# A change to a kernel

A Trainium2 kernel in Tile. Each change is traced through the code before it is run; then its result is given, and at the end why.

## The inputs

From the reference program:

~~~python
kernel_name = 'mk_seq_preln_d1_jaxref_r4_4589a2'
~~~

The reference program's inputs, by name, type and shape:

~~~text
L0_attn_hidden_states: float32 [4, 512, 512]
L0_attn_Wq: float32 [512, 1024]
L0_attn_Wk: float32 [512, 1024]
L0_attn_Wv: float32 [512, 2048]
L0_attn_Wg: float32 [512, 2048]
L0_attn_Ws: float32 [512, 1024]
L0_attn_Wo: float32 [2048, 512]
L0_attn_g_norm_weight: float32 [128]
L0_ffn_gate_w: float32 [512, 1536]
L0_ffn_up_w: float32 [512, 1536]
L0_ffn_down_w: float32 [1536, 512]
L0_ffn_gate_scale: float32 [1536]
L0_ffn_up_scale: float32 [1536]
L0_ffn_down_scale: float32 [512]
~~~

## The kernel

This version passes the check below.

~~~python
from contextlib import ExitStack
import concourse.bass as bass
import concourse.tile as tile
from concourse import mybir
from concourse._compat import with_exitstack
from concourse.masks import make_identity
F32 = mybir.dt.float32
F32R = mybir.dt.float32r
I32 = mybir.dt.int32
AF = mybir.ActivationFunctionType
ALU = mybir.AluOpType
AX = mybir.AxisListType
P = 128
EPS = 1e-5
@with_exitstack
def kernel_body(
    ctx: ExitStack,
    tc: tile.TileContext,
    x: bass.AP,
    Wq: bass.AP,
    Wk: bass.AP,
    Wv: bass.AP,
    Wg: bass.AP,
    Ws: bass.AP,
    Wo: bass.AP,
    g_norm: bass.AP,
    gate_w: bass.AP,
    up_w: bass.AP,
    down_w: bass.AP,
    gate_scale: bass.AP,
    up_scale: bass.AP,
    down_scale: bass.AP,
    out: bass.AP,
):
    nc = tc.nc
    B, T, D = x.shape
    DK = M = 64
    DV = 128
    H = Wq.shape[1] // DK
    FF = gate_w.shape[1]
    NT = T // P
    KC = D // P
    HG = 2
    NG = H // HG
    HM = HG * M
    HV = HG * DV
    NFC = FF // P
    QSCALE = DK ** -0.5
    const = ctx.enter_context(tc.tile_pool(name="const", bufs=1))
    resid = ctx.enter_context(tc.tile_pool(name="resid", bufs=1))
    wpool = ctx.enter_context(tc.tile_pool(name="wpool", bufs=2))
    one = ctx.enter_context(tc.tile_pool(name="one", bufs=1))
    two = ctx.enter_context(tc.tile_pool(name="two", bufs=2))
    dram = ctx.enter_context(tc.tile_pool(name="dram", bufs=1, space=bass.MemoryType.DRAM))
    ps = ctx.enter_context(tc.tile_pool(name="ps", bufs=2, space=bass.MemoryType.PSUM))
    ps1 = ctx.enter_context(tc.tile_pool(name="ps1", bufs=1, space=bass.MemoryType.PSUM))
    x1 = [resid.tile([P, NT, D], F32, tag=f"x1_{b}", name=f"x1_{b}") for b in range(B)]
    def load_x(b, split):
        src = x[b].rearrange("(n p) d -> p n d", p=P)
        if split:
            for n in range(NT):
                (nc.scalar if n % 2 else nc.sync).dma_start(x1[b][:, n, :], src[:, n, :])
        else:
            nc.sync.dma_start(x1[b], src)
    WCOLS = 3 * KC * HM + 2 * KC * HV + HG * D
    def cut(w, start, chunks, width):
        return w[:, start : start + chunks * width].rearrange("p (c n) -> p c n", c=chunks)
    def load_attn_weights(g):
        w = wpool.tile([P, WCOLS], F32, tag="w", name=f"wa_{g}")
        v, at = {}, 0
        for nm, src, width in (("s", Ws, HM), ("k", Wk, HM), ("q", Wq, HM), ("v", Wv, HV), ("g", Wg, HV)):
            v[nm] = cut(w, at, KC, width)
            at += KC * width
            nc.sync.dma_start(
                v[nm], src[:, g * width : (g + 1) * width].rearrange("(c p) n -> p c n", p=P)
            )
        v["o"] = cut(w, at, HG, D)
        nc.sync.dma_start(v["o"], Wo[g * HV : (g + 1) * HV, :].rearrange("(c p) n -> p c n", p=P))
        return v
    rounded = [
        dram.tile([P, 3, D], F32, tag=f"rounded_{c}", name=f"rounded_{c}") for c in range(NFC)
    ]
    CH = 3
    HOMES = (
        [("st", "kT", "qT"), ("e", "kn", "okT"), ("eT", "ok", "rzT")],
        [("v", "wT"), ("sg", "a0"), ("og", "a1")],
    )
    fw = {}
    def load_ffn_buffer(c0):
        w = wpool.tile([P, CH, 3, D], F32R, tag="w", name=f"wf_{c0}")
        for k in range(CH):
            nc.sync.dma_start(w[:, k].bitcast(F32), rounded[c0 + k])
            fw[c0 + k] = tuple(w[:, k, m, :] for m in range(3))
    def load_ffn_homes(c0, homes):
        for c, tags in enumerate(homes, c0):
            parts = []
            for tag in tags:
                n = 2 if len(tags) == 2 and not parts else 1
                m = len(parts)
                w = one.tile([P, n, D], F32R, tag=tag, name=f"wf_{c}_{m}")
                nc.sync.dma_start(w.bitcast(F32), rounded[c][:, m : m + n, :])
                parts += [w[:, i, :] for i in range(n)]
            fw[c] = tuple(parts)
    aw = {}
    load_x(0, True)
    aw[0] = load_attn_weights(0)
    for b in range(1, B):
        load_x(b, False)
    aw[1] = load_attn_weights(1)
    ident = const.tile([P, P], F32, tag="ident", name="ident")
    make_identity(nc, ident)
    tri = const.tile([P, P], F32, tag="tri", name="tri")
    nc.gpsimd.memset(tri, 1.0)
    nc.gpsimd.affine_select(
        out=tri,
        in_=tri,
        compare_op=ALU.is_ge,
        fill=0.0,
        base=0,
        pattern=[[1, P]],
        channel_multiplier=-1,
    )
    mhalf = const.tile([P, NT * HG], F32, tag="mhalf", name="mhalf")
    nc.gpsimd.memset(mhalf, -0.5)
    dsc = const.tile([P, D], F32, tag="dsc", name="dsc")
    NS = 2 * NFC + 1
    srow = const.tile([NS, P], F32, tag="srow", name="srow")
    scol = const.tile([P, NS], F32, tag="scol", name="scol")
    gwh = const.tile([P, 1], F32, tag="gwh", name="gwh")
    def load_scales():
        nc.gpsimd.dma_start(dsc, down_scale.partition_broadcast(P))
        nc.gpsimd.dma_start(srow[0:NFC, :], gate_scale.rearrange("(c p) -> c p", p=P))
        nc.gpsimd.dma_start(srow[NFC : 2 * NFC, :], up_scale.rearrange("(c p) -> c p", p=P))
        nc.gpsimd.dma_start(srow[2 * NFC : NS, :], g_norm.rearrange("(c p) -> c p", p=P))
    def scale_columns():
        pt = ps.tile([P, 512], F32, tag="tr", name="ps_scol")
        nc.tensor.transpose(pt[:, :NS], srow, ident[:NS, :NS])
        nc.vector.tensor_copy(scol, pt[:, :NS])
        nc.vector.tensor_scalar_mul(gwh, scol[:, 2 * NFC : NS], 0.5)
    xnT = [None] * B
    xlo = [None] * B
    def layernorm_T(b, which):
        src = x1[b]
        split = which == 2
        dst = resid.tile([P, KC, T], F32R if split else F32, tag=f"xnT_{b}", name=f"xnT{which}_{b}")
        low = resid.tile([P, KC, T], F32R, tag=f"xlo_{b}", name=f"xlo_{b}") if split else None
        stats = two.tile([P, NT, 6], F32, tag="stats", name=f"stats{which}_{b}")
        mv = two.tile([P, NT, 2], F32, tag="mv", name=f"mv{which}_{b}")
        rstd = two.tile([P, NT], F32, tag="rstd", name=f"rstd{which}_{b}")
        parts = [slice(n, n + 1) for n in range(NT)] if (b, which) == (0, 1) else [slice(0, NT)]
        def measure(part):
            for n in range(NT)[part]:
                nc.vector.bn_stats(stats[:, n, :], src[:, n, :])
                nc.vector.bn_aggr(mv[:, n, :], stats[:, n, :])
            nc.vector.tensor_scalar_add(rstd[:, part], mv[:, part, 1], EPS)
            nc.gpsimd.tensor_tensor(rstd[:, part], rstd[:, part], mhalf[:, part], ALU.pow)
        xn = {}
        def normalise(n):
            if n < len(parts):
                measure(parts[n])
            if 0 < n <= NT:
                n -= 1
                xn[n] = two.tile([P, D], F32, tag="xn", name=f"xn{which}_{b}_{n}")
                nc.vector.tensor_scalar(
                    xn[n], src[:, n, :], mv[:, n, 0:1], rstd[:, n : n + 1], ALU.subtract, ALU.mult
                )
        def step(n):
            pt = ps.tile([P, KC, P], F32, tag="tr", name=f"ps_xn{which}_{b}_{n}")
            for c in range(KC):
                nc.tensor.transpose(pt[:, c, :], xn[n][:, c * P : (c + 1) * P], ident)
            normalise(n + 3)
            cols = slice(n * P, (n + 1) * P)
            nc.scalar.copy(dst[:, :, cols], pt)
            if split:
                nc.vector.tensor_tensor(
                    low[:, :, cols], pt, dst[:, :, cols].bitcast(F32), ALU.subtract
                )
        for n in range(3):
            normalise(n)
        xnT[b], xlo[b] = dst, low
        return [lambda n=n: step(n) for n in range(NT)]
    steps = []
    def next_step():
        if steps:
            steps.pop(0)()
    def project_T(w, b, col0, name):
        pp = ps.tile([P, T], F32, tag="proj", name=name)
        for c in range(KC):
            nc.tensor.matmul(
                pp, w[:, c, col0 : col0 + P], xnT[b][:, c, :], start=(c == 0), stop=(c == KC - 1)
            )
        return pp
    def project_block(pp, w, b, half, r):
        n = 2 * half + r
        for c in range(KC):
            nc.tensor.matmul(
                pp[:, r, :],
                xnT[b][:, c, n * P : (n + 1) * P],
                w[:, c, :],
                start=(c == 0),
                stop=(c == KC - 1),
            )
    def transpose_4(src, name):
        pt = ps.tile([P, NT, P], F32, tag="tr", name=name)
        for n in range(NT):
            s = src[:, n, :] if len(src.shape) == 3 else src[:, n * P : (n + 1) * P]
            nc.tensor.transpose(pt[:, n, :], s, ident)
        return pt
    def diagonal_blocks(lT, rT, name):
        pa = [ps.tile([P, NT, P], F32, tag="att", name=f"ps_{name}_{h}") for h in range(HG)]
        for n in range(NT):
            cols = slice(n * P, (n + 1) * P)
            for h in range(HG):
                rows = slice(h * M, (h + 1) * M)
                nc.tensor.matmul(pa[h][:, n, :], lT[rows, cols], rT[rows, cols], start=True, stop=True)
        blocks = []
        for h in range(HG):
            a = one.tile([P, NT, P], F32, tag=f"a{h}", name=f"{name}_{h}")
            nc.vector.tensor_tensor(a, pa[h], tri.unsqueeze(1).to_broadcast([P, NT, P]), ALU.mult)
            blocks.append(a)
        return blocks
    def add_up(state, pt):
        nc.vector.tensor_copy(state[:, 0, :], pt[:, 0, :])
        for n in range(1, NT - 1):
            nc.vector.tensor_tensor(state[:, n, :], pt[:, n, :], state[:, n - 1, :], ALU.add)
    def states(left, right, width, name):
        pt = ps.tile([P, NT - 1, width], F32, tag="tr", name=name)
        for n in range(NT - 1):
            for h in range(HG):
                nc.tensor.matmul(
                    pt[h * M : (h + 1) * M, n, :],
                    left[:, n, h * M : (h + 1) * M],
                    right[:, n, h * width : (h + 1) * width],
                    start=True,
                    stop=True,
                )
        return pt
    NH = NT * HG
    LAST = f"{NG - 1}_{B - 1}"
    def attention_unit(g, b, before, beside):
        u = f"{g}_{b}"
        w = aw[g]
        pp = project_T(w["s"], b, 0, f"ps_s_{u}")
        st = one.tile([P, T], F32, tag="st", name=f"st_{u}")
        nc.vector.tensor_scalar(st, pp, 32.0, -32.0, ALU.min, ALU.max)
        eT = one.tile([P, T], F32, tag="eT", name=f"eT_{u}")
        nc.scalar.activation(eT, st, AF.Exp)
        pp = project_T(w["k"], b, 0, f"ps_k_{u}")
        kT = one.tile([P, T], F32, tag="kT", name=f"kT_{u}")
        nc.scalar.copy(kT, pp)
        rzT = one.tile([P, T], F32, tag="rzT", name=f"rzT_{u}")
        nc.vector.tensor_tensor_scan(rzT, eT, eT, 0.0, ALU.add, ALU.max)
        nc.vector.reciprocal(rzT, rzT)
        pp = project_T(w["q"], b, 0, f"ps_q_{u}")
        qT = one.tile([P, T], F32, tag="qT", name=f"qT_{u}")
        nc.scalar.mul(qT, pp, QSCALE)
        pt = transpose_4(eT, f"ps_e_{u}")
        e = one.tile([P, NT, HM], F32, tag="e", name=f"e_{u}")
        nc.vector.tensor_copy(e, pt)
        pt = transpose_4(kT, f"ps_kn_{u}")
        kn = one.tile([P, NT, HM], F32, tag="kn", name=f"kn_{u}")
        nc.scalar.copy(kn, pt)
        v = one.tile([P, NT, HV], F32, tag="v", name=f"v_{u}")
        pp = ps.tile([P, 2, HV], F32, tag="proj", name=f"ps_v_{u}_0")
        project_block(pp, w["v"], b, 0, 0)
        project_block(pp, w["v"], b, 0, 1)
        nc.scalar.copy(v[:, 0:2, :], pp)
        pt = states(kn, e, M, f"ps_sk_{u}")
        sk = one.tile([P, NT - 1, M], F32, tag="sk", name=f"sk_{u}")
        for work in beside:
            work()
        add_up(sk, pt)
        a = diagonal_blocks(kT, qT, f"a_{u}")
        pp = ps.tile([P, 2, HV], F32, tag="proj", name=f"ps_v_{u}_1")
        project_block(pp, w["v"], b, 1, 0)
        project_block(pp, w["v"], b, 1, 1)
        nc.scalar.copy(v[:, 2:4, :], pp)
        next_step()
        if before is not None:
            oT = one.tile([P, HG, T], F32, tag="oT", name=f"oT_{u}")
            transpose_output(oT, *before, 0)
        pok = ps1.tile([P, T], F32, tag="acc", name=f"ps_ok_{u}")
        for n in range(1, NT):
            cols = slice(n * P, (n + 1) * P)
            for h in range(HG):
                rows = slice(h * M, (h + 1) * M)
                nc.tensor.matmul(
                    pok[rows, cols], sk[rows, n - 1, :], qT[rows, cols], start=(n == 1), stop=False
                )
        for n in range(NT):
            for h in range(HG):
                rows = slice(h * M, (h + 1) * M)
                nc.tensor.matmul(
                    pok[rows, n * P : (n + 1) * P],
                    e[:, n, rows],
                    a[h][:, n, :],
                    start=False,
                    stop=(n == NT - 1),
                )
        okT = one.tile([P, T], F32, tag="okT", name=f"okT_{u}")
        nc.vector.tensor_tensor(okT, pok, rzT, ALU.mult)
        psv = states(e, v, DV, f"ps_sv_{u}")
        sv = one.tile([P, NT - 1, DV], F32, tag="sv", name=f"sv_{u}")
        add_up(sv, psv)
        next_step()
        sg = one.tile([P, NT, HV], F32, tag="sg", name=f"sg_{u}")
        def gate(half, pp):
            th = two.tile([P, 2, HV], F32, tag="ez", name=f"th_{u}_{half}")
            nc.scalar.activation(th, pp, AF.Tanh, scale=0.5)
            nc.vector.scalar_tensor_tensor(
                sg[:, 2 * half : 2 * half + 2, :], th, 1.0, pp, ALU.add, ALU.mult
            )
        pg = [ps.tile([P, 2, HV], F32, tag="proj", name=f"ps_g_{u}_{half}") for half in range(2)]
        project_block(pg[0], w["g"], b, 0, 0)
        pt = transpose_4(okT, f"ps_okn_{u}").rearrange("p n (h m) -> p (n h) m", m=M)
        mx = two.tile([P, NH], F32, tag="mx", name=f"mx_{u}")
        nc.vector.tensor_reduce(mx, pt, AX.X, ALU.max)
        ok = one.tile([P, NH, M], F32, tag="ok", name=f"ok_{u}")
        nc.vector.tensor_tensor(ok, pt, mx.unsqueeze(2).to_broadcast([P, NH, M]), ALU.subtract)
        nc.scalar.activation(ok, ok, AF.Exp)
        sm = two.tile([P, NH], F32, tag="sm", name=f"sm_{u}")
        nc.vector.tensor_reduce(sm, ok, AX.X, ALU.add)
        nc.vector.scalar_tensor_tensor(sm, sm, EPS, sm, ALU.mult, ALU.mult)
        project_block(pg[0], w["g"], b, 0, 1)
        gate(0, pg[0])
        if before is not None:
            transpose_output(oT, *before, 1)
        project_block(pg[1], w["g"], b, 1, 0)
        pt = transpose_4(ok.rearrange("p (n h) m -> p n (h m)", h=HG), f"ps_w_{u}")
        wT = one.tile([P, T], F32, tag="wT", name=f"wT_{u}")
        nc.vector.tensor_tensor(wT, pt.rearrange("p n t -> p (n t)"), rzT, ALU.mult)
        project_block(pg[1], w["g"], b, 1, 1)
        gate(1, pg[1])
        bb = diagonal_blocks(eT, wT, f"b_{u}")
        next_step()
        if before is not None:
            project_output(before[0], before[1], oT)
        else:
            next_step()
        po = ps1.tile([P, HG, NT, DV], F32, tag="acc", name=f"ps_ov_{u}")
        for n in range(1, NT):
            for h in range(HG):
                rows = slice(h * M, (h + 1) * M)
                nc.tensor.matmul(
                    po[:, h, n, :],
                    wT[rows, n * P : (n + 1) * P],
                    sv[rows, n - 1, :],
                    start=(n == 1),
                    stop=False,
                )
        for h in range(HG):
            for n in range(NT):
                nc.tensor.matmul(
                    po[:, h, n, :],
                    bb[h][:, n, :],
                    v[:, n, h * DV : (h + 1) * DV],
                    start=False,
                    stop=(n == NT - 1),
                )
        og = one.tile([P, HG, NT, DV], F32, tag="og", name=f"og_{u}")
        for h in range(HG):
            nc.scalar.activation(og[:, h], po[:, h], AF.Square)
        rs = two.tile([P, HG, NT], F32, tag="rs", name=f"rs_{u}")
        nc.vector.tensor_reduce(rs, og, AX.X, ALU.add)
        nc.vector.scalar_tensor_tensor(
            rs, rs, 1.0 / DV, sm.rearrange("p (n h) -> p h n", h=HG), ALU.mult, ALU.add
        )
        nc.gpsimd.tensor_tensor(rs, rs, mhalf.rearrange("p (h n) -> p h n", h=HG), ALU.pow)
        nc.vector.tensor_tensor(og, po, rs.unsqueeze(3).to_broadcast([P, HG, NT, DV]), ALU.mult)
        nc.gpsimd.tensor_tensor(og, og, sg.rearrange("p n (h v) -> p h n v", h=HG), ALU.mult)
        return g, b, og
    def transpose_output(oT, g, b, og, h):
        pt = transpose_4(og[:, h], f"ps_oT_{g}_{b}_{h}")
        nc.scalar.activation(oT[:, h, :], pt.rearrange("p n t -> p (n t)"), AF.Copy, scale=gwh)
    def project_output(g, b, oT):
        u = f"{g}_{b}"
        for n in range(NT):
            pp = ps.tile([P, D], F32, tag="proj", name=f"ps_o_{u}_{n}")
            for h in range(HG):
                nc.tensor.matmul(
                    pp,
                    oT[:, h, n * P : (n + 1) * P],
                    aw[g]["o"][:, h, :],
                    start=(h == 0),
                    stop=(h == HG - 1),
                )
            nc.vector.tensor_tensor(x1[b][:, n, :], x1[b][:, n, :], pp, ALU.add)
            if n == 1 and u != LAST:
                next_step()
        if b == B - 1:
            if g + 2 < NG:
                aw[g + 2] = load_attn_weights(g + 2)
            else:
                load_ffn_buffer((g + 2 - NG) * 2 * CH)
    QMAX = 464.0
    BIG = 3.0e38
    to_round = [(c, m) for c in range(NFC) for m in range(3)]
    staged = []
    def stage():
        if to_round:
            c, m = to_round.pop(0)
            cols = slice(c * P, (c + 1) * P)
            w = two.tile([P, D], F32, tag="qw", name=f"qw_{c}_{m}")
            if m < 2:
                src = (gate_w, up_w)[m][:, cols].rearrange("(c p) n -> p c n", p=P)
                nc.sync.dma_start(w.rearrange("p (c n) -> p c n", n=P), src)
            else:
                nc.sync.dma_start(w, down_w[cols, :])
            staged.append((c, m, w))
    def quantize():
        if not staged:
            return
        c, m, w = staged.pop(0)
        stage()
        a = one.tile([P, D], F32, tag="qa", name=f"qa_{c}_{m}")
        t = one.tile([P, D], F32, tag="qt", name=f"qt_{c}_{m}")
        nc.vector.tensor_scalar(t.bitcast(I32), w.bitcast(I32), 0x7FFFFFFF, None, ALU.bitwise_and)
        nc.vector.tensor_scalar(a.bitcast(I32), w.bitcast(I32), 0x7F800000, None, ALU.bitwise_and)
        nc.vector.tensor_scalar(t, t, QMAX, BIG, ALU.is_gt, ALU.mult)
        nc.vector.scalar_tensor_tensor(a, a, 2.0 ** -6, t, ALU.max, ALU.max)
        nc.vector.scalar_tensor_tensor(t, a, 1.5 * 2.0 ** 20, w, ALU.mult, ALU.add)
        q = one.tile([P, D], F32, tag="qq", name=f"qq_{c}_{m}")
        nc.vector.scalar_tensor_tensor(q, a, -1.5 * 2.0 ** 20, t, ALU.mult, ALU.add)
        nc.sync.dma_start(rounded[c][:, m, :], q)
    def project_split(w, b, name):
        pp = ps.tile([P, T], F32, tag="proj", name=name)
        for c in range(KC):
            for x in (xnT[b], xlo[b]):
                nc.tensor.matmul(
                    pp,
                    w[:, c * P : (c + 1) * P],
                    x[:, c, :],
                    start=(c == 0 and x is xnT[b]),
                    stop=(c == KC - 1 and x is xlo[b]),
                )
        return pp
    def ffn_hidden(b, c):
        u = f"{b}_{c}"
        gs = scol[:, c : c + 1]
        us = scol[:, NFC + c : NFC + c + 1]
        pg = project_split(fw[c][0], b, f"ps_fg_{u}")
        act = two.tile([P, T], F32, tag="ez", name=f"act_{u}")
        nc.scalar.activation(act, pg, AF.Silu, scale=gs)
        pu = project_split(fw[c][1], b, f"ps_fu_{u}")
        h = two.tile([P, T], F32, tag="h", name=f"h_{u}")
        nc.vector.scalar_tensor_tensor(h, pu, us, act, ALU.mult, ALU.mult)
        hi = two.tile([P, T], F32R, tag="qw", name=f"hi_{u}")
        nc.scalar.copy(hi, h)
        lo = one.tile([P, T], F32R, tag=("qa", "qt")[c % 2], name=f"lo_{u}")
        nc.vector.tensor_tensor(lo, h, hi.bitcast(F32), ALU.subtract)
        return hi, lo
    def ffn_down(b, c, parts, sums):
        def end(n):
            y = two.tile([P, D], F32, tag="xn", name=f"y_{b}_{n}")
            nc.vector.tensor_tensor(y, sums[n], dsc, ALU.mult)
            add = nc.vector if b == B - 1 and n % 2 else nc.gpsimd
            add.tensor_tensor(x1[b][:, n, :], x1[b][:, n, :], y, ALU.add)
            nc.sync.dma_start(out[b, n * P : (n + 1) * P, :], x1[b][:, n, :])
        for n in (2, 3, 0, 1):
            for k in range(2):
                nc.tensor.matmul(
                    sums[n],
                    parts[k][:, n * P : (n + 1) * P],
                    fw[c][2],
                    start=(c == 0 and k == 0),
                    stop=(c == NFC - 1 and k == 1),
                )
            if c == NFC - 1 and n > 1:
                end(n)
        if c == NFC - 1:
            for n in range(2):
                end(n)
    EVERY = {
        mybir.EngineType.PE,
        mybir.EngineType.DVE,
        mybir.EngineType.Activation,
        mybir.EngineType.Pool,
        mybir.EngineType.SP,
    }
    with tc.manual_schedule(engines=EVERY):
        for step in layernorm_T(0, 1):
            step()
        before = None
        for g in range(NG):
            for b in range(B):
                beside = []
                if g == 0 and b + 1 < B:
                    beside = [lambda: steps.extend(layernorm_T(b + 1, 1))]
                    if b == 0:
                        beside.append(load_scales)
                elif g == NG - 1 and b >= 2:
                    beside = [lambda: steps.extend(layernorm_T(b - 2, 2))]
                elif 0 < g < NG - 1:
                    beside = [quantize] * (2 if b % 2 else 1)
                if (g, b) == (0, B - 1):
                    beside = [stage]
                before = attention_unit(g, b, before, beside)
                if before[:2] == (0, 0):
                    scale_columns()
        assert not to_round and not staged
        prev = None
        for b in range(B):
            for c in range(NFC):
                h = ffn_hidden(b, c)
                if (b, c) == (0, 0):
                    load_ffn_homes(CH, HOMES[0])
                if (b, c) == (0, 1):
                    steps += layernorm_T(B - 2, 2)
                    oT = one.tile([P, HG, T], F32, tag="oT", name="oT_last")
                    for head in range(HG):
                        transpose_output(oT, *before, head)
                if (b, c) == (0, 2):
                    project_output(before[0], before[1], oT)
                    load_ffn_homes(3 * CH, HOMES[1])
                if (b, c) == (0, 6):
                    steps += layernorm_T(B - 1, 2)
                if prev is not None:
                    pb, pc, parts = prev
                    if pc == 0:
                        acc = ps1.tile([P, 2, D], F32, tag="acc", name=f"ps_fd_{pb}")
                        sums = [acc[:, n, :] for n in range(2)]
                        sums += [
                            ps.tile([P, D], F32, tag="att", name=f"ps_fe_{pb}_{n}") for n in range(2)
                        ]
                    ffn_down(pb, pc, parts, sums)
                if b == 0 and c > 1:
                    next_step()
                prev = (b, c, h)
        ffn_down(*prev, sums)
_INS = [
    "L0_attn_hidden_states",
    "L0_attn_Wq",
    "L0_attn_Wk",
    "L0_attn_Wv",
    "L0_attn_Wg",
    "L0_attn_Ws",
    "L0_attn_Wo",
    "L0_attn_g_norm_weight",
    "L0_ffn_gate_w",
    "L0_ffn_up_w",
    "L0_ffn_down_w",
    "L0_ffn_gate_scale",
    "L0_ffn_up_scale",
    "L0_ffn_down_scale",
]
_OUTS = [((4, 512, 512), "float32")]
def kernel(**inputs):
    import numpy as _np
    import concourse.bacc as _bacc
    import concourse.tile as _tile
    from concourse import mybir as _mybir
    from concourse.bass_utils import run_bass_kernel_spmd as _run
    nc = _bacc.Bacc("TRN2", target_bir_lowering=False, num_devices=1)
    arrays, args = {}, []
    for name in _INS:
        a = _np.ascontiguousarray(inputs[name])
        arrays[f"in_{name}_dram"] = a
        args.append(nc.dram_tensor(f"in_{name}_dram", a.shape, _mybir.dt.from_np(a.dtype), kind="ExternalInput").ap())
    for i, (shape, dtype) in enumerate(_OUTS):
        dt = _mybir.dt.from_np(_np.dtype(dtype))
        args.append(nc.dram_tensor(f"out_{i}_dram", shape, dt, kind="ExternalOutput").ap())
    with _tile.TileContext(nc) as tc:
        kernel_body(tc, *args)
    r = _run(nc, [arrays], core_ids=[0])
    got = tuple(r.results[0][f"out_{i}_dram"] for i in range(len(_OUTS)))
    return got[0]
~~~

## The check

Each version is built for the chip and then run in the instruction-level simulator with its race detector on. The run must end, and the outputs must be finite and agree with the reference within bounds. A version can fail by a data race, a semaphore race, a deadlock, NaN or inf, wrong values, a read of memory that it has not written, or a refusal by the build. The simulator fills memory that was never written with NaN and refuses most reads of bytes that still belong to an earlier tile. Tile gives a tile its slot at its first write; tiles of one tag take their slots in the order in which the code first writes them, while other ready work may be reordered; a deadlock over slots is found when the kernel is built.

## Change 1, to the kernel above

~~~diff
--- before.py
+++ after.py
@@ -83,7 +83,7 @@
     CH = 3
     HOMES = (
         [("st", "kT", "qT"), ("e", "kn", "okT"), ("eT", "ok", "rzT")],
-        [("v", "wT"), ("sg", "a0"), ("og", "a1")],
+        [("v", "wT"), ("oT", "a0"), ("og", "a1")],
     )
     fw = {}
     def load_ffn_buffer(c0):
@@ -183,9 +183,10 @@
     def next_step():
         if steps:
             steps.pop(0)()
-    def project_T(w, b, col0, name):
-        pp = ps.tile([P, T], F32, tag="proj", name=name)
-        for c in range(KC):
+    def project_T(w, b, col0, name, pp=None, chunks=None):
+        if pp is None:
+            pp = ps.tile([P, T], F32, tag="proj", name=name)
+        for c in chunks or range(KC):
             nc.tensor.matmul(
                 pp, w[:, c, col0 : col0 + P], xnT[b][:, c, :], start=(c == 0), stop=(c == KC - 1)
             )
@@ -303,15 +304,13 @@
         sv = one.tile([P, NT - 1, DV], F32, tag="sv", name=f"sv_{u}")
         add_up(sv, psv)
         next_step()
-        sg = one.tile([P, NT, HV], F32, tag="sg", name=f"sg_{u}")
-        def gate(half, pp):
-            th = two.tile([P, 2, HV], F32, tag="ez", name=f"th_{u}_{half}")
+        sg = []
+        def gate(h, pp):
+            th = two.tile([P, T], F32, tag="ez", name=f"th_{u}_{h}")
             nc.scalar.activation(th, pp, AF.Tanh, scale=0.5)
-            nc.vector.scalar_tensor_tensor(
-                sg[:, 2 * half : 2 * half + 2, :], th, 1.0, pp, ALU.add, ALU.mult
-            )
-        pg = [ps.tile([P, 2, HV], F32, tag="proj", name=f"ps_g_{u}_{half}") for half in range(2)]
-        project_block(pg[0], w["g"], b, 0, 0)
+            sg.append(one.tile([P, T], F32, tag=f"sg{h}", name=f"sg_{u}_{h}"))
+            nc.vector.scalar_tensor_tensor(sg[h], th, 1.0, pp, ALU.add, ALU.mult)
+        pg = project_T(w["g"], b, 0, f"ps_g_{u}_0", None, (0, 1))
         pt = transpose_4(okT, f"ps_okn_{u}").rearrange("p n (h m) -> p (n h) m", m=M)
         mx = two.tile([P, NH], F32, tag="mx", name=f"mx_{u}")
         nc.vector.tensor_reduce(mx, pt, AX.X, ALU.max)
@@ -321,16 +320,16 @@
         sm = two.tile([P, NH], F32, tag="sm", name=f"sm_{u}")
         nc.vector.tensor_reduce(sm, ok, AX.X, ALU.add)
         nc.vector.scalar_tensor_tensor(sm, sm, EPS, sm, ALU.mult, ALU.mult)
-        project_block(pg[0], w["g"], b, 0, 1)
-        gate(0, pg[0])
+        project_T(w["g"], b, 0, None, pg, (2, 3))
+        gate(0, pg)
         if before is not None:
             transpose_output(oT, *before, 1)
-        project_block(pg[1], w["g"], b, 1, 0)
+        pg = project_T(w["g"], b, DV, f"ps_g_{u}_1", None, (0, 1))
         pt = transpose_4(ok.rearrange("p (n h) m -> p n (h m)", h=HG), f"ps_w_{u}")
         wT = one.tile([P, T], F32, tag="wT", name=f"wT_{u}")
         nc.vector.tensor_tensor(wT, pt.rearrange("p n t -> p (n t)"), rzT, ALU.mult)
-        project_block(pg[1], w["g"], b, 1, 1)
-        gate(1, pg[1])
+        project_T(w["g"], b, DV, None, pg, (2, 3))
+        gate(1, pg)
         bb = diagonal_blocks(eT, wT, f"b_{u}")
         next_step()
         if before is not None:
@@ -367,11 +366,12 @@
         )
         nc.gpsimd.tensor_tensor(rs, rs, mhalf.rearrange("p (h n) -> p h n", h=HG), ALU.pow)
         nc.vector.tensor_tensor(og, po, rs.unsqueeze(3).to_broadcast([P, HG, NT, DV]), ALU.mult)
-        nc.gpsimd.tensor_tensor(og, og, sg.rearrange("p n (h v) -> p h n v", h=HG), ALU.mult)
-        return g, b, og
-    def transpose_output(oT, g, b, og, h):
+        return g, b, og, sg
+    def transpose_output(oT, g, b, og, sg, h):
         pt = transpose_4(og[:, h], f"ps_oT_{g}_{b}_{h}")
-        nc.scalar.activation(oT[:, h, :], pt.rearrange("p n t -> p (n t)"), AF.Copy, scale=gwh)
+        nc.vector.scalar_tensor_tensor(
+            oT[:, h, :], pt.rearrange("p n t -> p (n t)"), gwh, sg[h], ALU.mult, ALU.mult
+        )
     def project_output(g, b, oT):
         u = f"{g}_{b}"
         for n in range(NT):
@@ -434,6 +434,7 @@
                     stop=(c == KC - 1 and x is xlo[b]),
                 )
         return pp
+    KEPT = 3
     def ffn_hidden(b, c):
         u = f"{b}_{c}"
         gs = scol[:, c : c + 1]
@@ -444,30 +445,36 @@
         pu = project_split(fw[c][1], b, f"ps_fu_{u}")
         h = two.tile([P, T], F32, tag="h", name=f"h_{u}")
         nc.vector.scalar_tensor_tensor(h, pu, us, act, ALU.mult, ALU.mult)
-        hi = two.tile([P, T], F32R, tag="qw", name=f"hi_{u}")
+        if b == B - 1 and c >= NFC - KEPT:
+            both = resid.tile([P, 2, T], F32R, tag=f"xlo_{c - NFC + KEPT}", name=f"both_{u}")
+            hi, lo = both[:, 0, :], both[:, 1, :]
+        else:
+            hi = two.tile([P, T], F32R, tag="qw", name=f"hi_{u}")
+            lo = one.tile([P, T], F32R, tag=("qa", "qt")[c % 2], name=f"lo_{u}")
         nc.scalar.copy(hi, h)
-        lo = one.tile([P, T], F32R, tag=("qa", "qt")[c % 2], name=f"lo_{u}")
         nc.vector.tensor_tensor(lo, h, hi.bitcast(F32), ALU.subtract)
         return hi, lo
-    def ffn_down(b, c, parts, sums):
+    def ffn_down(b, chunks, sums):
         def end(n):
             y = two.tile([P, D], F32, tag="xn", name=f"y_{b}_{n}")
             nc.vector.tensor_tensor(y, sums[n], dsc, ALU.mult)
-            add = nc.vector if b == B - 1 and n % 2 else nc.gpsimd
+            add = nc.vector if b == B - 1 else nc.gpsimd
             add.tensor_tensor(x1[b][:, n, :], x1[b][:, n, :], y, ALU.add)
             nc.sync.dma_start(out[b, n * P : (n + 1) * P, :], x1[b][:, n, :])
+        last = chunks[-1][0] == NFC - 1
         for n in (2, 3, 0, 1):
-            for k in range(2):
-                nc.tensor.matmul(
-                    sums[n],
-                    parts[k][:, n * P : (n + 1) * P],
-                    fw[c][2],
-                    start=(c == 0 and k == 0),
-                    stop=(c == NFC - 1 and k == 1),
-                )
-            if c == NFC - 1 and n > 1:
+            for c, parts in chunks:
+                for k in range(2):
+                    nc.tensor.matmul(
+                        sums[n],
+                        parts[k][:, n * P : (n + 1) * P],
+                        fw[c][2],
+                        start=(c == 0 and k == 0),
+                        stop=(c == NFC - 1 and k == 1),
+                    )
+            if last and n > 1:
                 end(n)
-        if c == NFC - 1:
+        if last:
             for n in range(2):
                 end(n)
     EVERY = {
@@ -498,7 +505,7 @@
                 if before[:2] == (0, 0):
                     scale_columns()
         assert not to_round and not staged
-        prev = None
+        prev, kept = None, []
         for b in range(B):
             for c in range(NFC):
                 h = ffn_hidden(b, c)
@@ -512,7 +519,7 @@
                 if (b, c) == (0, 2):
                     project_output(before[0], before[1], oT)
                     load_ffn_homes(3 * CH, HOMES[1])
-                if (b, c) == (0, 6):
+                if (b, c) == (1, 0):
                     steps += layernorm_T(B - 1, 2)
                 if prev is not None:
                     pb, pc, parts = prev
@@ -522,11 +529,14 @@
                         sums += [
                             ps.tile([P, D], F32, tag="att", name=f"ps_fe_{pb}_{n}") for n in range(2)
                         ]
-                    ffn_down(pb, pc, parts, sums)
-                if b == 0 and c > 1:
+                    if pb == B - 1 and pc >= NFC - KEPT:
+                        kept.append((pc, parts))
+                    else:
+                        ffn_down(pb, [(pc, parts)], sums)
+                if c > 1:
                     next_step()
                 prev = (b, c, h)
-        ffn_down(*prev, sums)
+        ffn_down(B - 1, kept + [(c, h)], sums)
 _INS = [
     "L0_attn_hidden_states",
     "L0_attn_Wq",
~~~

### Trace

1. Hunks in order.
   - `HOMES[1]`: tag "sg" becomes "oT" as home of FFN chunk 10.
   - `project_T`: optional `pp` and `chunks`.
   - Gate: now computed transposed, `sg` a list of two [128,512] tiles, tags sg0 and sg1; `pg` tiles come one at a time from tag "proj".
   - Unit end: the gpsimd multiply by `sg` goes, and `sg` is returned. `transpose_output` multiplies by `gwh` and `sg[h]` on VectorE.
   - `ffn_hidden`: for b=3 and the last three chunks, hi/lo sit in `resid` tags xlo_0..xlo_2.
   - `ffn_down`: takes a list of chunks, and the last batch's adds are all on VectorE.
   - Main loop: `kept`; `layernorm_T(B - 1, 2)` moves from (0,6) to (1,0); `next_step()` for any b with c > 1.

2. Sizes. The output is (4,512,512), so B=4, NT=4, KC=4. `load_ffn_buffer` loads chunks 0..2 and 6..8, and the homes load 3..5 and 9..11, so NFC=12 and there are 36 pieces to round. Each middle g quantizes 1+2+1+2=6 of them, so NG-2=6 and NG=8.

3. Space and homes. Old sg was 4 x 256 x 4 = 4096 bytes; sg0 and sg1 are 2048 each, so there is no growth. oT is [P,2,512], 4096 bytes, and the home part `w` with n=2 is [P,2,512], an equal size. Does the home overwrite a live oT? `project_output(before[0], before[1], oT)` stands just before `load_ffn_homes(3 * CH, HOMES[1])`, and the new tile waits for oT's release. This place is sound.

4. Gate arithmetic. `project_T(w["g"], b, DV, ...)` gives columns 128..255 on partitions and tokens on the free axis, one full 2 KiB bank. The first call covers c=0,1 with start at c=0, the second c=2,3 with stop at 3. Between them PE writes only "tr" and, for head 1, nothing in this bank. The Trainium skill's PSUM page says a `first_mm` clears only its own bank, so the partial sum survives. `sg[0]` is filled by gate(0) and `sg[1]` by gate(1).

5. `transpose_output`: `pt` is the only PSUM tensor input, `gwh` is a [P,1] F32 scalar and `sg[h]` is in SBUF. The skill allows VectorE one PSUM tensor input. Partition = v index on all three, so og·gwh·sg equals the former product. `gwh` is written by `scale_columns()` after unit (0,0), and the first use is in unit (0,1).

6. Lifetime of sg, one slot per tag: head 0 of the previous unit is transposed before pok, while the new sg0 is written at `gate(0, pg)` later. Head 1 is transposed right after gate(0), and the new sg1 is written at gate(1) later. The unpacking `*before` yields g, b, og, sg, matching the new signature. Order is consistent, so no cycle arises here.

7. `both` in xlo_0..2: [P,2,512] is 4 KiB in an 8 KiB slot. xlo_2's last reader is `project_split` of (2,11), well before (3,9). Sound.

8. `kept`: at (3,10) chunk 9 is appended, at (3,11) chunk 10, and the last call adds (11,h). At (3,9) chunk 8 still goes through the plain call. Starts only at c==0, stops at c==11. The totals are complete.

9. Moved layernorm: who else uses its slots? In `layernorm_T`, `xn[n] = two.tile([P, D], F32, tag="xn", ...)` and `for n in range(3): normalise(n)` write xn[0] and xn[1] at creation. Tag "xn" has two slots. `end(n)` in `ffn_down` also takes `y = two.tile([P, D], F32, tag="xn", ...)`.

10. The former order: created at (0,6), steps at (0,6)..(0,9), so all xn tiles were read before the y tiles of batch 0 at (1,0). The earlier layernorm for batch 2 is created at (0,1) and runs its steps at (0,2)..(0,5); its slots are free too.

11. The new order at (1,0): `ffn_hidden(1,0)`; then `steps += layernorm_T(B - 1, 2)` writes xn[0] and xn[1], filling both slots. `prev` is (0,11,...), so `ffn_down(0, [(11, parts)], sums)` runs with `last` true and calls end(2). Its y needs an "xn" slot. The tiles holding the slots are read only by `step(0)` and `step(1)`, at `nc.tensor.transpose(pt[:, c, :], xn[n][:, ...], ident)`. `if c > 1: next_step()` is false at c=0 and c=1, so step(0) is issued at (1,2).

12. Can PE reach step(0) while VectorE stands at y? The block is `tc.manual_schedule(engines=EVERY)`, which names all five engines; read as keeping each engine in the written order, the path is this. After y(0,2) VectorE still owes end(3), end(0), end(1). PE issues ffn_hidden(1,1), whose two "proj" tiles can take the slots freed by (1,0), as that chunk's VectorE reads come before y. Then PE meets `ffn_down(1, [(0, ...)])`: sums[2] is a new "att" tile and both att slots hold ps_fe_0_2 and ps_fe_0_3. ps_fe_0_2 is released only by the `tensor_tensor(y, sums[n], dsc, ALU.mult)` that is itself stuck. PE stops there, before (1,2).

13. The cycle: y waits for the release of xn[0]; that needs the transposes of step(0); these stand behind PE's ffn_down(1,0); that needs ps_fe_0_2 released; that needs y. Would another order of work save it? step(0)'s transposes need only xn[0] and a "tr" bank, so freely reordered PE work could break the cycle; the manual schedule over all engines speaks against that. The inside of that call is not printed.

14. Later steps, for completeness: with c > 1 in b=1, steps would run at (1,2)..(1,5), well before batch 3 needs xnT_3. No separate fault there.

15. Weighing: the gate rewrite, homes and kept chunks hold. The move of the batch-3 layernorm to just before batch 0's `end` calls puts four y tiles behind two xn tiles whose readers come two iterations later. A slot deadlock, found at build time, is the forecast; the remaining doubt is whether PE work may be pulled forward.

Verdict before the run: it deadlocks (chance of passing: 7 in 100).

### Result

The version deadlocked.

~~~text
DeadlockException: Deadlock detected!
Tile ps_fe_1_0_8469 (needed by I-8471, InstMatmult from kernel.py::468) is waiting for a slot of tag 'att' of pool 'ps' (bufs=2); all of that tag's slots are held by ps_fe_0_0_7959, ps_fe_0_1_7960.
Tile y_0_2_8420 (needed by I-8421, InstTensorTensor from kernel.py::460) is waiting for a slot of tag 'xn' of pool 'two' (bufs=2); all of that tag's slots are held by xn2_3_0_8414, xn2_3_1_8416.
If the tiles on a line above must be live at the same time, raise bufs= for their tag or give some of them another tag.
  line 572, in kernel: with _tile.TileContext(nc) as tc:
~~~

## Trying a fix

Steps 11 to 13 found it. y_0_2_8420 waits for an "xn" slot held by xn2_3_0_8414 and xn2_3_1_8416, while ps_fe_1_0_8469 waits behind ps_fe_0_0_7959 and ps_fe_0_1_7960. Creating that layernorm after batch 0's end calls, at (1,1), puts the y tiles first.

~~~diff
--- before.py
+++ after.py
@@ -520,5 +520,5 @@
                     project_output(before[0], before[1], oT)
                     load_ffn_homes(3 * CH, HOMES[1])
-                if (b, c) == (1, 0):
+                if (b, c) == (1, 1):
                     steps += layernorm_T(B - 1, 2)
                 if prev is not None:
~~~

At (1,1) all four y tiles of batch 0 precede xn[0] and xn[1]. No end call follows until (2,0), and the four steps run at (1,2) to (1,5), reading every xn tile. No space is added, and xnT_3 is first needed at (3,0). The remaining risk is a fault hidden later, in the `both` tiles or the kept chunks; their slots and start and stop counts recount cleanly. Chance of passing: 93 in 100.

The patched version passed the check.

The pass confirms that the deadlock is gone and that the check finds no other fault; no run tested the gate, homes or kept-chunk hunks alone, and the patched version was not run on a chip. The patch cures the fault and keeps every part of the change. It gives up only the layernorm's early start beside batch 0's last `ffn_down`. By the same reasoning, creating it at `(1, 0)` just below that `ffn_down` call should also do; that version was not run.

## Why change 1 failed

Tiles of one tag are first written in code order, and a tile written while all slots are held waits for the last reader of an earlier one. The check's section states the order and the message shows the wait. That reader must therefore not stand behind work that waits for the new tile. In the kernel above, creation at `(0, 6)` let all four steps finish by `(0, 9)`, before any `end`.

On a chip. The build stops while the instructions are being ordered, so no program exists and nothing reaches a chip.

The trace in hindsight. The forecast was right, and by the real cause. Steps 11 to 13 decided it.

Step 12 is false in its names: "both att slots hold ps_fe_0_2 and ps_fe_0_3" and "ps_fe_0_2 is released only by". The name uses n from `for n in range(2)`, so they are ps_fe_0_0 and ps_fe_0_1; they back sums[2] and sums[3]. Step 13 repeats the false name in "that needs ps_fe_0_2 released"; the tile is ps_fe_0_0. Step 15's "whose readers come two iterations later" holds for xn[0] alone: `step(1)`, which reads xn[1], is issued at `(1, 3)`, three iterations later.

Steps 12 and 13 leaned on the unprinted inside of `tc.manual_schedule(engines=EVERY)`. The result settles that doubt for this build: the transposes were not pulled ahead. The pass of the patched version agrees with the conclusions of steps 3 to 8, though it tests none of them alone.

To carry over. When a helper that writes tiles at creation is moved, list every other user of its tags between that write and the step that reads the tiles, and check whether the reading engine must first pass work that waits on that user.
